# Linear-attention tail: scaled outputs of two PSUM banks moved to SBUF, vector finish order retuned, last output matmuls handed to the next phase

A Trainium2 kernel in raw Bass, reviewed for correctness before it was run.

## The reference

~~~python
import numpy as np
import jax
import jax.numpy as jnp
def _softmax(x, axis=-1):
    return jax.nn.softmax(x, axis=axis)
def _gelu(x):
    return jax.nn.gelu(x, approximate=True)
def _silu(x):
    return jax.nn.silu(x)
def _sigmoid(x):
    return jax.nn.sigmoid(x)
def _layernorm(x, axis=-1, eps=1e-05):
    m = jnp.mean(x, axis=axis, keepdims=True)
    v = jnp.var(x, axis=axis, keepdims=True)
    return (x - m) / jnp.sqrt(v + eps)
def _scatter_add(tgt, idx, src, axis=0):
    return tgt.at[idx].add(src)
def _segment_sum(src, seg, n):
    return jax.ops.segment_sum(src, seg, n)
kernel_name = 'mk_seq_postln_d1_jaxref_r4_85837c'
def setup_inputs(seed: int=0):
    np.random.seed(seed)
    _w = jnp.asarray
    def _L0_attn_setup():
        import jax, jax.numpy as jnp
        import numpy as np
        H = 256
        NH = 16
        L = 4
        B = 4
        N = 512
        EPS_LN = 1e-12
        def gelu(x):
            return jax.nn.gelu(x, approximate=False)
        def layernorm(x, g, b):
            m = jnp.mean(x, axis=-1, keepdims=True)
            v = jnp.mean((x - m) ** 2, axis=-1, keepdims=True)
            return (x - m) / jnp.sqrt(v + EPS_LN) * g + b
        def conv1d_grouped(x, w, b, groups):
            y = jax.lax.conv_general_dilated(x, w, window_strides=(1,), padding=[(2, 2)], dimension_numbers=('NCH', 'OIH', 'NCH'), feature_group_count=groups)
            return y + b[None, :, None]
        def rope(x):
            b, n, c = x.shape
            half = c // 2
            inv = 1.0 / 10000.0 ** (jnp.arange(0, c, 2, dtype=jnp.float32) / c)
            freqs = jnp.arange(n, dtype=jnp.float32)[:, None] * inv[None, :]
            freqs = jnp.repeat(freqs, 2, axis=-1)
            cos, sin = (jnp.cos(freqs), jnp.sin(freqs))
            xp = x.reshape(b, n, half, 2)
            xr = jnp.stack([-xp[..., 1], xp[..., 0]], axis=-1).reshape(b, n, c)
            return x * cos + xr * sin
        def linear_attention(x, Wq, bq, Wk, bk, Wv, bv, g, bb):
            b, n, c = x.shape
            hd = c // NH
            q = gelu(x @ Wq + bq) + 0.21
            k = gelu(x @ Wk + bk) + 0.21
            v = x @ Wv + bv
            q_r = rope(q)
            k_r = rope(k)
            to_h = lambda t: t.reshape(b, n, NH, hd).transpose(0, 2, 1, 3)
            q, k, v, q_r, k_r = map(to_h, (q, k, v, q_r, k_r))
            kmean = jnp.mean(k, axis=2, keepdims=True)
            z = 1.0 / (jnp.einsum('bhnd,bhmd->bhnm', q, kmean) + 1e-06)
            kv = jnp.einsum('bhnd,bhne->bhde', k_r, v) / n
            out = jnp.einsum('bhnd,bhde->bhne', q_r, kv) * z
            out = out.transpose(0, 2, 1, 3).reshape(b, n, c)
            return layernorm(out + x, g, bb)
        key = jax.random.key(seed)
        ks = jax.random.split(key, 10)
        s = 0.02
        r = lambda k, sh: jax.random.normal(k, sh, dtype=jnp.float32) * s
        d = {}
        d['x'] = jax.random.normal(ks[0], (B, N, H), dtype=jnp.float32)
        d['conv1_w'] = r(ks[1], (4 * H, 1, 5))
        d['conv1_b'] = jnp.zeros((4 * H,), jnp.float32)
        d['conv2_w'] = r(ks[2], (H, 4, 5))
        d['conv2_b'] = jnp.zeros((H,), jnp.float32)
        d['ln0_g'] = jnp.ones((H,), jnp.float32)
        d['ln0_b'] = jnp.zeros((H,), jnp.float32)
        d['Wq'] = r(ks[3], (L, H, H))
        d['bq'] = jnp.zeros((L, H), jnp.float32)
        d['Wk'] = r(ks[4], (L, H, H))
        d['bk'] = jnp.zeros((L, H), jnp.float32)
        d['Wv'] = r(ks[5], (L, H, H))
        d['bv'] = jnp.zeros((L, H), jnp.float32)
        d['lnA_g'] = jnp.ones((L, H), jnp.float32)
        d['lnA_b'] = jnp.zeros((L, H), jnp.float32)
        d['W1'] = r(ks[6], (H, 4 * H))
        d['b1'] = jnp.zeros((4 * H,), jnp.float32)
        d['W2'] = r(ks[7], (4 * H, H))
        d['b2'] = jnp.zeros((H,), jnp.float32)
        d['ln2_g'] = jnp.ones((H,), jnp.float32)
        d['ln2_b'] = jnp.zeros((H,), jnp.float32)
        return d
    _L0_attn_in = _L0_attn_setup()
    def _L0_ffn_setup():
        import jax, jax.numpy as jnp
        import numpy as np
        TOP_K = 32
        TEMPERATURE = 1.0
        PARAM_SCALE = 0.02
        def _compose_weight(logits, A, B):
            vals, idx = jax.lax.top_k(logits, TOP_K)
            w = jax.nn.softmax(vals / TEMPERATURE)
            A_sel = A[idx]
            B_sel = B[idx]
            return jnp.einsum('k,kir,kro->io', w, A_sel, B_sel)
        key = jax.random.key(seed)
        ks = jax.random.split(key, 7)
        B, S, D, F, P, R = (2, 256, 256, 1024, 64, 64)
        x = jax.random.normal(ks[0], (B, S, D), dtype=jnp.float32)
        fc1_A = jax.random.normal(ks[1], (P, D, R), dtype=jnp.float32) * PARAM_SCALE
        fc1_B = jax.random.normal(ks[2], (P, R, F), dtype=jnp.float32) * PARAM_SCALE
        fc2_A = jax.random.normal(ks[3], (P, F, R), dtype=jnp.float32) * PARAM_SCALE
        fc2_B = jax.random.normal(ks[4], (P, R, D), dtype=jnp.float32) * PARAM_SCALE
        fc1_logits = jax.random.normal(ks[5], (P,), dtype=jnp.float32)
        fc2_logits = jax.random.normal(ks[6], (P,), dtype=jnp.float32)
        return {'x': x, 'fc1_A': fc1_A, 'fc1_B': fc1_B, 'fc2_A': fc2_A, 'fc2_B': fc2_B, 'fc1_logits': fc1_logits, 'fc2_logits': fc2_logits}
    _L0_ffn_in = _L0_ffn_setup()
    _d = {'L0_attn_x': _L0_attn_in['x'], 'L0_attn_conv1_w': _L0_attn_in['conv1_w'], 'L0_attn_conv1_b': _L0_attn_in['conv1_b'], 'L0_attn_conv2_w': _L0_attn_in['conv2_w'], 'L0_attn_conv2_b': _L0_attn_in['conv2_b'], 'L0_attn_ln0_g': _L0_attn_in['ln0_g'], 'L0_attn_ln0_b': _L0_attn_in['ln0_b'], 'L0_attn_Wq': _L0_attn_in['Wq'], 'L0_attn_bq': _L0_attn_in['bq'], 'L0_attn_Wk': _L0_attn_in['Wk'], 'L0_attn_bk': _L0_attn_in['bk'], 'L0_attn_Wv': _L0_attn_in['Wv'], 'L0_attn_bv': _L0_attn_in['bv'], 'L0_attn_lnA_g': _L0_attn_in['lnA_g'], 'L0_attn_lnA_b': _L0_attn_in['lnA_b'], 'L0_attn_W1': _L0_attn_in['W1'], 'L0_attn_b1': _L0_attn_in['b1'], 'L0_attn_W2': _L0_attn_in['W2'], 'L0_attn_b2': _L0_attn_in['b2'], 'L0_attn_ln2_g': _L0_attn_in['ln2_g'], 'L0_attn_ln2_b': _L0_attn_in['ln2_b'], 'L0_ffn_fc1_A': _L0_ffn_in['fc1_A'], 'L0_ffn_fc1_B': _L0_ffn_in['fc1_B'], 'L0_ffn_fc2_A': _L0_ffn_in['fc2_A'], 'L0_ffn_fc2_B': _L0_ffn_in['fc2_B'], 'L0_ffn_fc1_logits': _L0_ffn_in['fc1_logits'], 'L0_ffn_fc2_logits': _L0_ffn_in['fc2_logits']}
    _x0 = _d['L0_attn_x']
    _d['L0_attn_x'] = jax.random.normal(jax.random.fold_in(jax.random.key(seed), 1), (8, 1024, 256), dtype=_x0.dtype)
    del _x0
    return _d
def reference(L0_attn_x, L0_attn_conv1_w, L0_attn_conv1_b, L0_attn_conv2_w, L0_attn_conv2_b, L0_attn_ln0_g, L0_attn_ln0_b, L0_attn_Wq, L0_attn_bq, L0_attn_Wk, L0_attn_bk, L0_attn_Wv, L0_attn_bv, L0_attn_lnA_g, L0_attn_lnA_b, L0_attn_W1, L0_attn_b1, L0_attn_W2, L0_attn_b2, L0_attn_ln2_g, L0_attn_ln2_b, L0_ffn_fc1_A, L0_ffn_fc1_B, L0_ffn_fc2_A, L0_ffn_fc2_B, L0_ffn_fc1_logits, L0_ffn_fc2_logits):
    def _L0_attn_ref(x, conv1_w, conv1_b, conv2_w, conv2_b, ln0_g, ln0_b, Wq, bq, Wk, bk, Wv, bv, lnA_g, lnA_b, W1, b1, W2, b2, ln2_g, ln2_b):
        import jax, jax.numpy as jnp
        import numpy as np
        H = 256
        NH = 16
        L = 4
        B = 4
        N = 512
        EPS_LN = 1e-12
        def gelu(x):
            return jax.nn.gelu(x, approximate=False)
        def layernorm(x, g, b):
            m = jnp.mean(x, axis=-1, keepdims=True)
            v = jnp.mean((x - m) ** 2, axis=-1, keepdims=True)
            return (x - m) / jnp.sqrt(v + EPS_LN) * g + b
        def conv1d_grouped(x, w, b, groups):
            y = jax.lax.conv_general_dilated(x, w, window_strides=(1,), padding=[(2, 2)], dimension_numbers=('NCH', 'OIH', 'NCH'), feature_group_count=groups)
            return y + b[None, :, None]
        def rope(x):
            b, n, c = x.shape
            half = c // 2
            inv = 1.0 / 10000.0 ** (jnp.arange(0, c, 2, dtype=jnp.float32) / c)
            freqs = jnp.arange(n, dtype=jnp.float32)[:, None] * inv[None, :]
            freqs = jnp.repeat(freqs, 2, axis=-1)
            cos, sin = (jnp.cos(freqs), jnp.sin(freqs))
            xp = x.reshape(b, n, half, 2)
            xr = jnp.stack([-xp[..., 1], xp[..., 0]], axis=-1).reshape(b, n, c)
            return x * cos + xr * sin
        def linear_attention(x, Wq, bq, Wk, bk, Wv, bv, g, bb):
            b, n, c = x.shape
            hd = c // NH
            q = gelu(x @ Wq + bq) + 0.21
            k = gelu(x @ Wk + bk) + 0.21
            v = x @ Wv + bv
            q_r = rope(q)
            k_r = rope(k)
            to_h = lambda t: t.reshape(b, n, NH, hd).transpose(0, 2, 1, 3)
            q, k, v, q_r, k_r = map(to_h, (q, k, v, q_r, k_r))
            kmean = jnp.mean(k, axis=2, keepdims=True)
            z = 1.0 / (jnp.einsum('bhnd,bhmd->bhnm', q, kmean) + 1e-06)
            kv = jnp.einsum('bhnd,bhne->bhde', k_r, v) / n
            out = jnp.einsum('bhnd,bhde->bhne', q_r, kv) * z
            out = out.transpose(0, 2, 1, 3).reshape(b, n, c)
            return layernorm(out + x, g, bb)
        b, n, c = x.shape
        h = x.transpose(0, 2, 1)
        h = conv1d_grouped(h, conv1_w, conv1_b, c)
        h = gelu(h)
        h = conv1d_grouped(h, conv2_w, conv2_b, c)
        h = h.transpose(0, 2, 1)
        h = layernorm(h + x, ln0_g, ln0_b)
        for i in range(Wq.shape[0]):
            h = linear_attention(h, Wq[i], bq[i], Wk[i], bk[i], Wv[i], bv[i], lnA_g[i], lnA_b[i])
        f = gelu(h @ W1 + b1) @ W2 + b2
        return layernorm(f + h, ln2_g, ln2_b)
    def _L0_ffn_ref(x, fc1_A, fc1_B, fc2_A, fc2_B, fc1_logits, fc2_logits):
        import jax, jax.numpy as jnp
        import numpy as np
        TOP_K = 32
        TEMPERATURE = 1.0
        PARAM_SCALE = 0.02
        def _compose_weight(logits, A, B):
            vals, idx = jax.lax.top_k(logits, TOP_K)
            w = jax.nn.softmax(vals / TEMPERATURE)
            A_sel = A[idx]
            B_sel = B[idx]
            return jnp.einsum('k,kir,kro->io', w, A_sel, B_sel)
        W1 = _compose_weight(fc1_logits, fc1_A, fc1_B)
        W2 = _compose_weight(fc2_logits, fc2_A, fc2_B)
        h = jax.nn.gelu(jnp.einsum('bsd,df->bsf', x, W1))
        return jnp.einsum('bsf,fd->bsd', h, W2)
    x = L0_attn_x
    x = _layernorm(x + _L0_attn_ref(x, L0_attn_conv1_w, L0_attn_conv1_b, L0_attn_conv2_w, L0_attn_conv2_b, L0_attn_ln0_g, L0_attn_ln0_b, L0_attn_Wq, L0_attn_bq, L0_attn_Wk, L0_attn_bk, L0_attn_Wv, L0_attn_bv, L0_attn_lnA_g, L0_attn_lnA_b, L0_attn_W1, L0_attn_b1, L0_attn_W2, L0_attn_b2, L0_attn_ln2_g, L0_attn_ln2_b), axis=-1)
    x = _layernorm(x + _L0_ffn_ref(x, L0_ffn_fc1_A, L0_ffn_fc1_B, L0_ffn_fc2_A, L0_ffn_fc2_B, L0_ffn_fc1_logits, L0_ffn_fc2_logits), axis=-1)
    return x
_drawn_inputs = setup_inputs
def setup_inputs(seed=0):
    import zlib
    import numpy as np
    out = dict(_drawn_inputs(seed))
    spreads = {'L0_attn_conv1_b': (0.0, 0.8),
     'L0_attn_conv2_b': (0.0, 0.1),
     'L0_attn_ln0_g': (1.0, 0.2),
     'L0_attn_ln0_b': (0.0, 0.1),
     'L0_attn_bq': (0.0, 0.8),
     'L0_attn_bk': (0.0, 0.8),
     'L0_attn_bv': (0.0, 0.1),
     'L0_attn_lnA_g': (1.0, 0.2),
     'L0_attn_lnA_b': (0.0, 0.1),
     'L0_attn_b1': (0.0, 0.454),
     'L0_attn_b2': (0.0, 0.1),
     'L0_attn_ln2_g': (1.0, 0.2),
     'L0_attn_ln2_b': (0.0, 0.1)}
    factors = {'L0_attn_conv1_w': 8.0,
     'L0_attn_conv2_w': 8.0,
     'L0_attn_Wq': 8.0,
     'L0_attn_Wk': 8.0,
     'L0_ffn_fc1_A': 8.0,
     'L0_ffn_fc1_B': 8.0,
     'L0_ffn_fc2_A': 8.0,
     'L0_ffn_fc2_B': 8.0,
     'L0_ffn_fc1_logits': 8.0,
     'L0_ffn_fc2_logits': 8.0}
    for name, (base, spread) in spreads.items():
        noise = np.random.default_rng([zlib.crc32(name.encode()), seed]).standard_normal(out[name].shape)
        drawn = base * np.exp(spread * noise) if base else spread * noise
        out[name] = jnp.asarray(drawn.astype(out[name].dtype))
    for name, factor in factors.items():
        out[name] = (out[name] * factor).astype(out[name].dtype)
    return out
~~~

## The kernel before

This version passed the check below.

Parts that the change does not touch are left out, as marked.

~~~python
import math
from collections import namedtuple
import concourse.bass as bass
from concourse import mybir
from contextlib import ExitStack
F32 = mybir.dt.float32
F32R = mybir.dt.float32r
I32 = mybir.dt.int32
ALU = mybir.AluOpType
ACT = mybir.ActivationFunctionType
X = mybir.AxisListType.X
P = 128
class Waits:
    def __init__(self, eng):
        self.eng, self.reached = eng, {}
    def wait_ge(self, sem, value):
        if value > self.reached.get(sem, 0):
            self.eng.wait_ge(sem, value)
            self.reached[sem] = value
def mm3(e, out, hi_lo, moving, start, stop):
    (wh, wl), (xh, xl) = hi_lo, moving
    e.matmul(out, wh, xh, start=start, stop=False)
# ... lines 23 to 27 left out
def conv_phase(nc, x, bands1, bands2, conv1_b, conv2_b, eye, u0, comp, tri, w_col, picks, prep, keep, place, sems, stack,
               d_u0, load_tables, load_tables_q):
    PAIRS, _, width = x.shape
    S = 4
    CP = bands1.shape[1] // (2 * P)
    COLS = width // CP - 1
    G = COLS // 2
    MT = G // P
    H = 32 * CP
    ROWS = 4
    HID = 6
    TILES = 2 * MT * S
    STEPS = PAIRS * CP
    PARTS = 4
    LAG = 2
    WARM = 12
    ctx = ExitStack()
    with ctx:
        sb = lambda n, s, d=F32: stack.enter_context(nc.sbuf_tensor(n, s, d))
        pb = lambda n, s: ctx.enter_context(nc.psum_tensor(n, s, F32))
        sem = lambda n: sems.enter_context(nc.semaphore("conv_" + n))
# ... lines 49 to 76 left out
        FIRST = [0, 1, 3, 5, CP]
# ... lines 78 to 82 left out
        GROUPS = TILES // S
        HALVES = 2 * GROUPS
# ... lines 85 to 91 left out
        def measure(e, w, q, half):
            g = half // 2
            w.wait_ge(s_y, CP * (q + 1))
            for s in range(2 * (half % 2), 2 * (half % 2) + 2):
                t = S * g + s
# ... lines 97 to 182 left out
        def tensor(e, first, second):
            w = Waits(e)
            def conv1(n):
                l, cp = n // CP % 2, n % CP
                w.wait_ge(d_x[l][part_of(cp)], 16 * (n // CP // 2 + 1))
                w.wait_ge(d_band1[part_of(cp)], 2 * 16 if part_of(cp) else 16)
                for second in range(2):
                    for half in range(2):
# ... lines 191 to 200 left out
            def conv2(n):
                cp, r = n % CP, n % 2
                w.wait_ge(s_edges, n + 1)
                w.wait_ge(d_band2[part_of(cp)], 2 * 16 if part_of(cp) else 16)
                w.wait_ge(s_convT, n)
                for d in range(2):
# ... lines 207 to 210 left out
            def to_tokens(n):
                w.wait_ge(d_eye, 16)
                w.wait_ge(rank.s_v, rank.ROW + 1)
                w.wait_ge(s_convT, n + 1)
                w.wait_ge(s_y, n)
                for t in range(2 * MT):
                    m = e.transpose(back_ps[:, t, :], convT[:, n % 2, t * P:(t + 1) * P], identity[:, :])
# ... lines 218 to 263 left out
        def vector(e, first):
# ... lines 265 to 272 left out
            def keep_rows(n):
                q, cp = n // CP, n % CP
                w.wait_ge(s_back, n + 1)
                w.wait_ge(s_ln, TILES * (q - 1))
                e.tensor_copy(y[q % 2][:, :, cp, :], back_ps[:, :, :]).then_inc(s_y, 1)
            e.memset(convT[:, :, 0:P], 0.0).then_inc(s_idle, 1)
            rank.vector(e)
# ... lines 280 to 295 left out
        class last:
# ... lines 297 to 309 left out
            def scalar(e, w, g):
                w.wait_ge(s_off, g + 1)
                w.wait_ge(d_h[2 * g // GROUPS], 16 * (PAIRS - 1))
                for s in range(S):
                    t = S * g + s
                    e.activation(h[:, t, :].rearrange("p (a c) -> p a c", c=8), token_tile(PAIRS - 1, g, s), ACT.Identity,
                                 bias=offset[:, t:t + 1], scale=rstd[:, t:t + 1]).then_inc(s_ln_last, 1)
            @staticmethod
            def sync(e, w, b):
# ... lines 319 to 323 left out
class Rank:
    def __init__(self, nc, place, sems, comp, tri, w_col, picks, rows_ps, picks_ps):
        self.comp, self.tri, self.w_col, self.picks = comp, tri, w_col, picks
        self.rows_ps, self.picks_ps = rows_ps, picks_ps
        N = self.N = comp["logits"].shape[1] // 2
        K = self.K = picks.shape[1] // 2
# ... lines 330 to 334 left out
        sem = lambda n: sems.enter_context(nc.semaphore("rank_" + n))
# ... lines 336 to 356 left out
    LESS_TOP, PLACES, ROW = 9, 14, 16
# ... lines 358 to 403 left out
    def tensor(self, e):
        K = self.K
# ... lines 406 to 410 left out
class Prep:
# ... lines 412 to 417 left out
    def allocate(self, nc, place, sems, ps, rows_ps):
        sem = lambda n: sems.enter_context(nc.semaphore("prep_" + n))
        L = self.L
# ... lines 421 to 438 left out
    def gpsimd(self, e, l):
# ... lines 440 to 446 left out
        i.then_inc(self.s_hi, 1)
    def gpsimd_load(self, e, l, to, done):
        e.wait_ge(self.d_out, 16 * (self.L if l else 1))
        e.dma_start(to[:, :, :, :], self.w_split[l:l + 1].rearrange("l p (a c n) -> (l p) a c n", a=2,
                                                                    c=self.CB)).then_inc(done, 16)
# ... lines 452 to 462 left out
    def tensor(self, e):
        CB, H, L = self.CB, self.H, self.L
# ... lines 465 to 478 left out
    def tensor_columns(self, e, identity):
        L = self.L
# ... lines 481 to 488 left out
    def vector_biases(self, e):
        L = self.L
# ... lines 491 to 502 left out
def attention_phase(nc, u_in, u_out, T, H, w_split, bias_qk, bias_v, keep, place, sems, stack, d_u0, d_u4, prefetch,
                    conv):
    B = u_in.shape[0]
    L = w_split.shape[0]
    TILES = T // P
    DUOS = TILES // 2
    CB = H // P
    NH = 16
    HD = H // NH
    LANES = 4
    TQ = 512
    QH = T // TQ
    HT = TILES // QH
    GR = 4
    D = P // GR
    UNITS = B * L
    PAIR = LANES * L
    RING = 4
    DEN = T // GR
    QUARTERS = P // D
    ctx = ExitStack()
    with ctx:
        sb = lambda n, s, d=F32: stack.enter_context(nc.sbuf_tensor(n, s, d))
        pb = lambda n, s: ctx.enter_context(nc.psum_tensor(n, s, F32))
        sem = lambda n: sems.enter_context(nc.semaphore("att_" + n))
        y_rows = [place[f"yB{s}"] for s in range(LANES)]
        kr, qc, qs, gT, v, gain, shift, kv_mask, mean_mask = (
            place[n] for n in ("kr", "qc", "qs", "gT", "v", "gain", "shift", "kv_mask", "mean_mask"))
        w_all = [keep["w_first"], keep["w_second"]]
        cos_k, sin_k, cos_q, sin_q = (place[n] for n in ("cos_k", "sin_k", "cos_q", "sin_q"))
# ... lines 533 to 550 left out
        offset = sb("offset", [P, 2, TILES])
        big = [pb(f"big{i}", [P, 512]) for i in range(GR)]
        ring = [pb(f"ring{i}", [P, 512]) for i in range(RING)]
        d_un, d_w = keep["d_un"], keep["d_w"]
        d_k, d_q, d_consts, d_rows = (keep[n] for n in ("d_k", "d_q", "d_masks", "d_rows"))
        d_sent = d_u4
        s_memset, s_hT, s_hi, s_lo, s_mul, s_res = (sem(n) for n in ("memset", "hT", "hi", "lo", "mul", "res"))
        s_k, s_gk, s_kt, s_ks, s_kr, d_qr = (sem(n) for n in ("k", "gk", "kt", "ks", "kr", "d_qr"))
        s_q, s_gelu, s_gq, s_qr, s_qd, s_v, s_vs = (sem(n) for n in ("q", "gelu", "gq", "qr", "qd", "v", "vs"))
        s_ksum, s_km, s_den, s_dens, s_dent, s_z = (sem(n) for n in ("ksum", "km", "den", "dens", "dent", "z"))
        s_kv, s_kvm, s_kvw = (sem(n) for n in ("kv", "kvm", "kvw"))
        s_out, s_turned, s_scaled, s_y = (sem(n) for n in ("out", "turned", "scaled", "y"))
        s_stats, s_mom, s_var, s_rstd, s_off, s_unit = (sem(n) for n in ("stats", "mom", "var", "rstd", "off", "unit"))
        lane = lambda n: n % LANES
        layer = lambda n: n // LANES % L
        y_of = lambda n: y_rows[lane(n)]
        batch_of = lambda n: n // PAIR * LANES + lane(n)
        rows_of = lambda a, b: a[b:b + 1].rearrange("a p (t c) -> (a p) t c", c=H)
        half = lambda x: slice(x * TQ, (x + 1) * TQ)
        quarter = lambda q, j: q.rearrange("p (a c) -> p a c", a=TILES)[:, :, D * j:D * j + D]
        table_q = lambda t, db, x: t[:, db, half(x)]
        TURN = ([("k", b) for b in range(4)] + [("kt", u) for u in range(4)] + [("q", 0), ("q", 1)] +
                [("q", 2), ("q", 3), ("den", 0), ("kv", 0)])
        place = {name: k for k, name in enumerate(TURN)}
        turn_of = lambda n, kind, b: len(TURN) * n + place[kind, b]
        ring_of = lambda n, kind, b: ring[turn_of(n, kind, b) % RING]
        emptied_by = {"k": (s_gk, 4), "kt": (s_ks, 4), "q": (s_gq, 4), "den": (s_z, 1), "kv": (s_kvw, 1)}
        def ring_empty(n, kind, b):
            k = turn_of(n, kind, b) - RING
            if k < 0:
                return conv.free["ring"][k]
            m, (before, i) = k // len(TURN), TURN[k % len(TURN)]
            if before == "q" and i >= 2:
                return s_qd, 2 * m + i - 1
            done, per = emptied_by[before]
            return done, per * m + i + 1
        def sync(e, then):
            w = Waits(e)
            firsts = [n for n in range(UNITS) if layer(n) == 0]
            def load_u(k):
                w.wait_ge(s_mul, 2 * firsts[k - 1] + 2)
# ... lines 592 to 602 left out
            load_u(1)
            for n in range(UNITS - 2):
                if n >= LANES and layer(n - LANES) == L - 1:
                    store(n - LANES)
                if layer(n) == 0 and n >= 1:
                    k = firsts.index(n) + 1
                    if k < len(firsts):
# ... lines 610 to 612 left out
            w.wait_ge(s_mul, 2 * firsts[-1] + 2)
            w.wait_ge(s_v, 4 * (UNITS - LANES))
            prefetch(e, (0, 1, 2))
            store(UNITS - 4)
            w.wait_ge(s_ks, 4 * UNITS)
            prefetch(e, (3, 4, 5))
            then(e)
        def gpsimd(e, then):
            w = Waits(e)
            conv.gpsimd(e)
# ... lines 623 to 636 left out
            def residual(n):
                y = y_of(n)
                src = u_next if layer(n) == 0 else y
                w.wait_ge(d_rows, 2 * 16)
                before = batch_of(n) - LANES
# ... lines 642 to 653 left out
            def rotate_q(n, x, db):
# ... lines 655 to 658 left out
                e.tensor_tensor(qc[:, db, cols], gT[:, db, cols], table_q(cos_q, db, x), ALU.mult)
                e.tensor_tensor(qs[:, db, cols], gT[:, db, cols], table_q(sin_q, db, x), ALU.mult).then_inc(s_qr, 1)
            def sum_q(n):
                w.wait_ge(s_qr, 2 * n + 2)
                w.wait_ge(s_qd, 2 * n + 2)
                for a in range(2):
                    e.dma_start(flat(qc)[a::2, :], flat(qs)[1 - a::2, :], accum_op=ALU.add).then_inc(d_qr, 16)
            def invert(n):
                two = n % 2
# ... lines 668 to 672 left out
                e.tensor_tensor(offset[:, two, :], minus_mean[:, :], rstd[:, two, :], ALU.mult).then_inc(s_off, 1)
            for n in range(UNITS):
                if lane(n) == 0 and 2 <= n // LANES + 1 < B // LANES * L:
                    load_w(n // LANES + 1)
                residual(n)
# ... lines 678 to 685 left out
                if n >= 2:
                    invert(n - 2)
            then(e, lambda g: invert(UNITS - 2 + g))
        def tensor(e, then):
            w = Waits(e)
# ... lines 691 to 694 left out
            def turn_u(n, x):
                src = u_next if layer(n) == 0 else y_of(n)
                if layer(n) == 0:
                    w.wait_ge(d_un, 16 * (batch_of(n) + 1))
                else:
                    w.wait_ge(s_unit, 8 * (n - LANES) + 4 * x + 4)
                for cb in range(CB):
                    bank = big[2 * x + cb]
                    w.wait_ge(s_vs, 4 * (n - 1) + 2 * x + cb + 1)
                    for t in range(HT):
# ... lines 705 to 707 left out
            def project(n, x, kind, db):
                b = 2 * x + db
                wt = weights(n, (H if kind == "k" else 0) + db * P, P)
                bank = ring_of(n, kind, b)
                w.wait_ge(*ring_empty(n, kind, b))
                w.wait_ge(s_lo, 4 * n + 2 * x + 2)
                for cb in range(CB):
                    m = mm3(e, bank[:, :], wt[cb], (hT_hi[:, cb, half(x)], hT_lo[:, cb, half(x)]), cb == 0, cb == CB - 1)
                m.then_inc(s_k if kind == "k" else s_q, 1)
            def turn_k(n, u):
                bank = ring_of(n, "kt", u)
                w.wait_ge(s_gk, 4 * n + 2 * (u // 2) + 2)
                w.wait_ge(*ring_empty(n, "kt", u))
                for t in range(2):
                    for db in range(CB):
                        m = e.transpose(bank[:, t * H + db * P:t * H + (db + 1) * P],
                                        gkT[:, db, (2 * u + t) * P:(2 * u + t + 1) * P], identity[:, :])
                m.then_inc(s_kt, 1)
            def values(n, u):
                wt = weights(n, 2 * H, H)
                w.wait_ge(s_y, 4 * (n - 1) + u + 1)
                w.wait_ge(s_lo, 4 * n + 4)
                for t in range(2):
                    tok = slice((2 * u + t) * P, (2 * u + t + 1) * P)
                    for cb in range(CB):
                        m = mm3(e, big[u][:, t * H:(t + 1) * H], (hT_hi[:, cb, tok], hT_lo[:, cb, tok]), wt[cb],
                                cb == 0, cb == CB - 1)
                m.then_inc(s_v, 1)
            def denominators(n):
                bank = ring_of(n, "den", 0)
                w.wait_ge(*ring_empty(n, "den", 0))
                w.wait_ge(s_gq, 4 * n + 4)
                w.wait_ge(s_km, n + 1)
                for db in range(CB):
                    for j in range(GR):
                        m = e.matmul(bank[D * j:D * j + D, 0:DEN], kmb[:, db, :], quarter(gT[:, db, :], j),
                                     start=db == 0, stop=db == CB - 1)
                m.then_inc(s_den, 1)
            def key_value(n):
# ... lines 747 to 749 left out
                for db in range(CB):
                    for u in range(DUOS):
                        w.wait_ge(s_kr, 4 * n + u + 1)
                        w.wait_ge(s_vs, 4 * n + u + 1)
                        for t in range(2):
                            for i in range(GR):
                                ch = t * H + db * P + D * i
                                m = e.matmul(bank[D * i:D * i + D, db * (D + 1):(db + 1) * (D + 1)],
                                             kr[:, u, ch:ch + D], v[:, 2 * u + t, CB * i + db, :],
                                             start=u == 0 and t == 0, stop=u == DUOS - 1 and t == 1)
                m.then_inc(s_kv, 1)
            def outputs(n):
                w.wait_ge(d_qr, 2 * 16 * (n + 1))
                w.wait_ge(s_kvw, n + 1)
                if n + 1 < UNITS:
                    w.wait_ge(s_lo, 4 * (n + 1) + 4)
                else:
                    w.wait_ge(s_vs, 4 * n + 4)
                for db in range(CB):
                    for j in range(QUARTERS):
                        for i in range(GR):
                            ch = slice(D * i, D * i + D)
                            out = big[i][D * j:D * j + D, :].rearrange("p (a d c) -> p a d c", a=TILES, d=CB)[:, :, db, :]
                            m = e.matmul(out, kv[ch, db, :], quarter(qc[ch, db, :], j), start=True, stop=True)
                m.then_inc(s_out, 1)
            conv.tensor(e, lambda: turn_u(0, 0), lambda: turn_u(0, 1))
            for n in range(UNITS):
                if n >= 1:
                    key_value(n - 1)
                    turn_u(n, 1)
                project(n, 0, "k", 0)
                project(n, 0, "k", 1)
                project(n, 1, "k", 0)
                project(n, 1, "k", 1)
                turn_k(n, 0)
                turn_k(n, 1)
                if n >= 1:
                    outputs(n - 1)
                turn_k(n, 2)
                turn_k(n, 3)
                for x in range(QH):
                    for db in range(CB):
                        project(n, x, "q", db)
                for u in range(DUOS):
                    values(n, u)
                if n + 1 < UNITS:
                    turn_u(n + 1, 0)
                denominators(n)
            key_value(UNITS - 1)
            outputs(UNITS - 1)
            then(e, lambda: None)
        def scalar(e, then):
            w = Waits(e)
            def split_u(n, x):
                for cb in range(CB):
                    w.wait_ge(s_hT, 4 * n + 2 * x + cb + 1)
                    w.wait_ge(s_v, 4 * (n - 1) + 2 * x + 2)
                    e.activation(hT_hi[:, cb, half(x)], big[2 * x + cb][:, :], ACT.Copy).then_inc(s_hi, 1)
            def gelu_k(n, x):
                for db in range(CB):
                    at = (layer(n) * 2 + 1) * CB + db
                    w.wait_ge(s_k, 4 * n + 2 * x + db + 1)
                    w.wait_ge(s_kt, 4 * (n - 1) + 2 * x + 2)
                    w.wait_ge(s_ksum, n)
                    w.wait_ge(s_memset, 1)
                    e.activation(gkT[:, db, half(x)], ring_of(n, "k", 2 * x + db)[:, :], ACT.Gelu,
                                 bias=bias_qk[:, at:at + 1], accum_out=k_sums[:, db, x:x + 1]).then_inc(s_gk, 1)
            def k_mean(n):
                w.wait_ge(s_ksum, n + 1)
                w.wait_ge(s_den, n)
                w.wait_ge(d_consts, 2 * 16)
                for db in range(CB):
                    k = e.activation(kmb[:, db, :], mean_mask[:, db, :], ACT.Copy, scale=km[:, db:db + 1])
                k.then_inc(s_km, 1)
            def gelu_q(n, x):
# ... lines 825 to 833 left out
            def copy_v(n, u):
                w.wait_ge(s_v, 4 * n + u + 1)
                w.wait_ge(s_kv, n)
                e.activation(v[:, 2 * u:2 * u + 2, :, 0:D].rearrange("p t g c -> p (t g) c"),
                             big[u][:, :].rearrange("p (g c) -> p g c", c=D), ACT.Copy).then_inc(s_vs, 1)
            def unit(n, o):
                y, two = y_of(n), n % 2
                w.wait_ge(s_off, n + 1)
                e.activation(y[:, o, :], y[:, o, :], ACT.Identity, bias=offset[:, two, o:o + 1],
                             scale=rstd[:, two, o:o + 1]).then_inc(s_unit, 1)
            def spread(n):
                w.wait_ge(s_mom, 8 * n + 8)
                w.wait_ge(s_off, n)
                w.wait_ge(s_memset, 1)
                e.activation(minus_mean[:, :], moments[:, :, 0], ACT.Copy, scale=-1.0)
                e.activation(var_eps[:, :], moments[:, :, 1], ACT.Identity, bias=epsilon[:, 0:1]).then_inc(s_var, 1)
            def shift_den(n):
# ... lines 851 to 855 left out
            wait_free(w, conv.free["biases"])
            for n in range(UNITS):
                if n >= 1:
                    shift_den(n - 1)
# ... lines 860 to 873 left out
                for u in range(DUOS):
                    copy_v(n, u)
                if n + 1 < UNITS:
                    split_u(n + 1, 0)
            shift_den(UNITS - 1)
            def last(g):
                n = UNITS - 3 + g // 2
                for o in range(4 * (g % 2), 4 * (g % 2) + 4):
                    unit(n, o)
                if g % 2:
# ... lines 884 to 886 left out
                    e.dma_start(rows_of(u_out, b), y_of(n)[:, :, :]).then_inc(d_sent[b % 2], 16)
            then(e, last, lambda g: spread(UNITS - 2 + g))
        def vector(e, then):
            w = Waits(e)
            def split_u(n, x):
                for cb in range(CB):
                    w.wait_ge(s_hi, 4 * n + 2 * x + cb + 1)
                    e.tensor_tensor(hT_lo[:, cb, half(x)], big[2 * x + cb][:, :], hT_hi[:, cb, half(x)].bitcast(F32),
                                    ALU.subtract).then_inc(s_lo, 1)
            def rotate_k(n, u):
# ... lines 897 to 905 left out
                                       ALU.add, ALU.mult).then_inc(s_ks, 1)
            def k_mean(n):
                w.wait_ge(s_gk, 4 * n + 4)
                w.wait_ge(s_km, n)
                e.tensor_reduce(km[:, :], k_sums[:, :, :], X, ALU.add).then_inc(s_ksum, 1)
            def rotate_q(n, db):
                g, cols = ring_of(n, "q", 2 + db)[:, :], half(1)
                w.wait_ge(s_gq, 4 * n + 3 + db)
                w.wait_ge(s_out, n)
                w.wait_ge(d_q, 2 * 16)
                e.scalar_tensor_tensor(qc[:, db, cols], g, 0.21, table_q(cos_q, db, 1), ALU.add, ALU.mult)
                e.scalar_tensor_tensor(qs[:, db, cols], g, 0.21, table_q(sin_q, db, 1), ALU.add, ALU.mult).then_inc(s_qd, 1)
            def turn(n, i):
                w.wait_ge(s_out, n + 1)
                e.transpose(big[i][:, :], big[i][:, :]).then_inc(s_turned, 1)
            def scale(n, i):
                out = big[i][:, :].rearrange("p (a n d) -> p a n d", a=TILES, d=HD)
                zb = z[:, :, 4 * i:4 * i + 4].unsqueeze(3).broadcast_to([P, TILES, 4, HD])
                w.wait_ge(s_turned, 4 * n + i + 1)
                w.wait_ge(s_z, n + 1)
                e.tensor_tensor(out, out, zb, ALU.mult).then_inc(s_scaled, 1)
            def add_h(n, i):
                heads = y_of(n)[:, :, 64 * i:64 * i + 64]
                w.wait_ge(s_scaled, 4 * n + i + 1)
                w.wait_ge(s_res, 2 * n + 2)
                e.tensor_tensor(heads, big[i][:, :].rearrange("p (a m) -> p a m", a=TILES), heads, ALU.add).then_inc(s_y, 1)
            def measure(n, g):
                y = y_of(n)
                w.wait_ge(s_y, 4 * n + 4)
                for a in range(HT * g, HT * g + HT):
                    e.bn_stats(stats[:, a, :], y[:, a, :]).then_inc(s_stats, 1)
                w.wait_ge(s_var, n)
                for a in range(HT * g, HT * g + HT):
                    w.wait_ge(s_stats, 8 * n + a + 1)
                    e.bn_aggr(moments[:, a, :], stats[:, a, :]).then_inc(s_mom, 1)
            def invert(n):
                bank = ring_of(n, "den", 0)
                w.wait_ge(s_dens, n + 1)
                e.transpose(bank[:, 0:DEN], bank[:, 0:DEN]).then_inc(s_dent, 1)
                w.wait_ge(s_dent, n + 1)
                w.wait_ge(s_scaled, 4 * n)
                e.reciprocal(z[:, :, :], bank[:, 0:DEN].rearrange("p (a n) -> p a n", a=TILES)[:, :, 0:NH]).then_inc(s_z, 1)
            def key_value(n):
                bank = ring_of(n, "kv", 0)
                sums = bank[:, 0:CB * (D + 1)].rearrange("p (c n) -> p c n", c=CB)
                masked = bank[:, P:P + CB * D].rearrange("p (c n) -> p c n", c=CB)
                w.wait_ge(s_kv, n + 1)
                w.wait_ge(d_consts, 2 * 16)
                w.wait_ge(s_kvw, n)
                e.tensor_scalar(kr_sum[:, :], sums[:, :, D], 1.0 / T, None, ALU.mult)
                e.tensor_tensor(masked, sums[:, :, 0:D], kv_mask[:, :, :], ALU.mult).then_inc(s_kvm, 1)
                w.wait_ge(s_kvm, n + 1)
                w.wait_ge(s_out, n)
                for db in range(CB):
                    at = (layer(n) * CB + db) * D
                    k = e.scalar_tensor_tensor(kv[:, db, :], bias_v[:, at:at + D], kr_sum[:, db:db + 1], masked[:, db, :],
                                               ALU.mult, ALU.add)
                k.then_inc(s_kvw, 1)
            FINISH = [[(turn, 0)], [(turn, 1), (scale, 0)], [(add_h, 0), (turn, 2)], [(scale, 1), (add_h, 1)],
                      [(turn, 3), (scale, 2)], [(add_h, 2), (scale, 3)], [(add_h, 3)]]
            def finish(n, k):
                for step, i in FINISH[k]:
                    step(n, i)
            conv.vector(e, lambda: split_u(0, 0))
            wait_free(w, conv.free["biases"])
            for n in range(UNITS):
                if n >= 1:
                    invert(n - 1)
                    key_value(n - 1)
                split_u(n, 1)
                if n >= 2:
                    measure(n - 2, 0)
                    measure(n - 2, 1)
                if n == 0:
                    conv.last.vector(e, w, 0)
                    conv.last.vector(e, w, 1)
                rotate_k(n, 0)
                k_mean(n)
                for u in range(1, DUOS):
                    rotate_k(n, u)
                    if n >= 1 and u < 3:
                        finish(n - 1, u - 1)
                if n >= 1:
                    for k in range(2, 7):
                        finish(n - 1, k)
                if n == 0:
                    for half_group in range(2, 2 * conv.last.groups):
                        conv.last.vector(e, w, half_group)
                for db in range(CB):
                    rotate_q(n, db)
                if n + 1 < UNITS:
                    split_u(n + 1, 0)
            invert(UNITS - 1)
            key_value(UNITS - 1)
            def last(k):
                if k in (0, 1):
                    measure(UNITS - 2, k)
                elif k < 9:
                    finish(UNITS - 1, k - 2)
                else:
                    measure(UNITS - 1, k - 9)
            then(e, last)
        free = {"hT": [(s_v, 4 * UNITS)], "gkT, kc": [(s_kt, 4 * UNITS), (s_kr, 4 * UNITS)],
                "tables of q": [(s_qr, 2 * UNITS), (s_qd, 2 * UNITS)], "ring": [(s_kvw, UNITS)], "masks": [(s_kvw, UNITS), (s_km, UNITS)], "big": [(s_y, 4 * UNITS)],
                "all": [(s_unit, 8 * UNITS)] + [(d, 16 * (B // 2)) for d in d_sent]}
        return Programs(sync, gpsimd, tensor, scalar, vector, free)
def ffn_phase(nc, x, u_in, out, w1, b1, w2, rows2, comp, identity, w_col, picks, place, sems, before, early,
              d_early, d_consts, d_u4, x1_at, y_at):
    B, T, H = x.shape
    F = w1.shape[1] // (H // P)
    CB, FB = H // P, F // P
    LANES = 2
    TOK = T // LANES
    TILES = TOK // P
    GEL = 5
    RING = 6
    B2, GAIN, SHIFT, H_GAIN, H_SHIFT = range(5)
    ctx = ExitStack()
    with ctx:
        sb = lambda n, s, d=F32: ctx.enter_context(nc.sbuf_tensor(n, s, d))
        sem = lambda n: sems.enter_context(nc.semaphore("ffn_" + n))
# ... lines 1027 to 1099 left out
        pb = lambda n, s: ctx.enter_context(nc.psum_tensor(n, s, F32))
# ... lines 1101 to 1121 left out
        PHASES = [(0, 0), (0, 1), (1, 0), (1, 1)]
# ... lines 1123 to 1127 left out
        TAKES = FB + TILES
# ... lines 1129 to 1135 left out
        ALL_BUT_LAST, LAST = (0, TILES - 1), (TILES - 1, TILES)
        def sync(e):
            compose.sync(e)
            w = Waits(e)
            def load_h(i):
                w.wait_ge(d_u4[i % 2], 16 * (i // 2 + 1))
                for s in range(LANES):
                    w.wait_ge(s_y, tile_no(i - 1, 0, s, TILES))
                    e.dma_start(rows(hs[s]), pick(h_rows, i, s)).then_inc(d_h[s], 16)
            def load_x(i):
# ... lines 1146 to 1168 left out
        def tensor(e, last):
# ... lines 1170 to 1223 left out
            TURN_AT = 5
# ... lines 1225 to 1233 left out
        def scalar(e, last, spread):
            w = Waits(e)
            def split_a(i, k, s):
                for cb in range(CB):
                    w.wait_ge(s_aT_ps, block_no(i, k, s, cb) + 1)
                    w.wait_ge(s_up, piece_no(i, k, s, 0) - (2 * FB if k else 2 * FB) + FB)
                    e.activation(aT[s][0][:, cb, :], turn[cb][:, :], ACT.Copy).then_inc(s_aT_hi, 1)
            def gelu(i, k, s):
                w.wait_ge(s_b1, 1)
                for fb in range(FB):
# ... lines 1244 to 1246 left out
                    e.activation(gel[:, n % GEL, :], bank_of(i, k, s, fb)[:, :], ACT.Gelu if k == 0 else ACT.Gelu_apprx_tanh,
                                 bias=b1s[:, fb:fb + 1] if k == 0 else 0.0).then_inc(s_gelu, 1)
            compose.scalar(e, last, spread, lambda: split_a(0, 0, 0))
            w.wait_ge(s_w_lo, 2)
# ... lines 1251 to 1260 left out
        def gpsimd(e, last):
# ... lines 1262 to 1269 left out
            def residual(i, s):
                w.wait_ge(d_h[s], 16 * (i + 1))
                w.wait_ge(s_aT_ps, block_no(i, 0, s, CB))
                e.tensor_tensor(hs[s][:, :, :], hs[s][:, :, :], rows(H_GAIN), ALU.mult).then_inc(s_scaled, 1)
                w.wait_ge(s_scaled, LANES * i + s + 1)
                e.tensor_tensor(hs[s][:, :, :], hs[s][:, :, :], rows(B2), ALU.add).then_inc(s_res, 1)
            def invert(i, which, s):
# ... lines 1277 to 1294 left out
            for a, b in (ALL_BUT_LAST, LAST):
                w.wait_ge(s_var, norm_no(B - 1, 2, 1) + (1 if b < TILES else 2))
                e.tensor_tensor(rstd[:, 1, a:b], var_eps[:, 1, a:b], minus_half[:, a:b], ALU.pow).then_inc(s_rstd, 1)
        def vector(e, last):
# ... lines 1299 to 1313 left out
            def evict(i, k, s):
# ... lines 1315 to 1323 left out
                for t in range(TILES):
                    w.wait_ge(s_main, tile_no(i, k, s, t) + 1)
                    e.tensor_tensor(y[s][:, t, :], bank_of(i, k, s, FB + t)[:, H:2 * H], y[s][:, t, :], ALU.add).then_inc(s_y, 1)
            def measure(i, which, s, eps):
                n = norm_no(i, which, s)
                if which == 1:
                    w.wait_ge(s_sum, LANES * i + s + 1)
                else:
                    w.wait_ge(s_y, tile_no(i, which // 2, s, TILES))
                for t in range(TILES):
                    e.bn_stats(stats[:, s, t, :], y[s][:, t, :]).then_inc(s_stats, 1)
# ... lines 1335 to 1372 left out
            def last_tiles(i, s, eps):
                n = norm_no(i, 2, s)
                w.wait_ge(s_ln1, LANES * TILES * i + TILES * (s + 1))
                for a, b in (ALL_BUT_LAST, LAST):
                    for t in range(a, b):
                        w.wait_ge(s_down, tile_no(i, 1, s, t) + 1)
                        e.tensor_tensor(y[s][:, t, :], bank_of(i, 1, s, FB + t)[:, 0:H], x1[s][:, t, :], ALU.add).then_inc(s_y, 1)
                        w.wait_ge(s_y, tile_no(i, 1, s, t) + 1)
                        e.bn_stats(stats[:, s, t, :], y[s][:, t, :]).then_inc(s_stats, 1)
                        w.wait_ge(s_stats, TILES * n + t + 1)
# ... lines 1383 to 1416 left out
def load_half(e, comp, picks, f, j, half, to, done):
    src = comp["AB" + str(f + 1)]
    N, R, K = src.shape[0], src.shape[1], picks.shape[1] // 2
    at = f * K + 2 * j + half
    chosen = e.value_load(picks[0:1, at:at + 1], min_val=0, max_val=N - 1)
    e.dma_start(to[half::2, :], src[bass.ds(chosen, 1)].rearrange("a r n -> (a r) n")).then_inc(done, 16)
def compose_phase(nc, up, down, comp, w_col, picks, place, sems, before, first, early, d_early):
    K = picks.shape[1] // 2
    DUOS = K // 2
    SPLIT = 3
    RAW = len(early)
    ctx = ExitStack()
    with ctx:
        pb = lambda n, s: ctx.enter_context(nc.psum_tensor(n, s, F32))
        sem = lambda n: sems.enter_context(nc.semaphore("comp_" + n))
        WIDTH = comp["AB1"].shape[2]
        D_IN = [up[0].shape[0] * up[0].shape[1], down[0].shape[0] * down[0].shape[1]]
        D_OUT = [up[0].shape[2], down[0].shape[2]]
# ... lines 1435 to 1452 left out
        FINISH = {2: 0, 4: 1, 5: 2, 6: 3, 7: 4, 9: 5, 10: 6, 11: 7, 12: 8, 13: 9, 15: 10}
        UNITS_AT = {3: 0, 5: 1, 8: 2, 10: 3, 18: 4, 19: 5}
        SPREAD_AT = {6: 0, 16: 1}
        FIRST_AT = {22: 0, 25: 1}
        TAKE_AT = DUOS + 7
        BIAS_AT = DUOS + 10
        ROWS_AT = len(duos) - 3
# ... lines 1460 to 1471 left out
        def tensor(e, last, rows):
            w = Waits(e)
            def multiply(n, between=None):
                f, j = duos[n]
                q = n % SPLIT
                A, B = (hi[:, q, A_cols(f)], lo[:, q, A_cols(f)]), (hi[:, q, B_cols(f)], lo[:, q, B_cols(f)])
# ... lines 1478 to 1490 left out
            for n in range(len(duos)):
                if n == DUOS:
                    w.wait_ge(s_zero, 1)
                    wait_free(w, before.free["big"])
                    for i in range(4):
                        e.matmul(acc[1][i][:, :], zero[:, 0:P], zero[:, :], start=True, stop=False)
# ... lines 1497 to 1568 left out
def overlay(nc, stack, place, uses):
    for use in uses:
        own = stack if use is uses[-1] else ExitStack()
        for name, shape, kind in use:
            place[name] = own.enter_context(nc.sbuf_tensor(name, shape, kind))
        if own is not stack:
            own.close()
def build(nc, t):
    comp = {n: t[n] for n in ("logits", "logit_col", "index", "AB1", "AB2")}
    K = comp["index"].shape[1] - 1
    L = t["wqkv"].shape[0]
    B, T, H = t["x"].shape
    TILES, CB, CP = T // P, H // P, H // 32
    with ExitStack() as ctx:
        sb = lambda n, s, d=F32: ctx.enter_context(nc.sbuf_tensor(n, s, d))
        sem = lambda n: ctx.enter_context(nc.semaphore(n))
# ... lines 1585 to 1611 left out
        layers.enter_context(nc.sbuf_tensor("second_start", [P, 32], F32))
# ... lines 1613 to 1663 left out
def layout(inputs):
# ... lines 1665 to 1667 left out
    H = x.shape[2]
    c1, c2 = f("conv1_w"), f("conv2_w")
    d = {"x": x}
    B, T = x.shape[:2]
# ... lines 1672 to 1689 left out
    d["bias1"] = np.ascontiguousarray(np.tile(bias1, (4, 1)))
# ... lines 1691 to 1694 left out
    L = f("Wq").shape[0]
# ... lines 1696 to 1708 left out
    sign = np.tile(np.array([-1, 1], np.float32), H // 2)
# ... lines 1710 to 1716 left out
    d["kv_mask"] = np.tile(same / np.float32(T), (1, 2))
    d["head_block"] = np.tile(same, (1, 2))
# ... lines 1719 to 1730 left out
    d["index"] = np.concatenate([n[:, None], np.tile(n[None, :32], (64, 1))], axis=1)
# ... lines 1732 to 1734 left out
def kernel(**inputs):
# ... lines 1736 to 1741 left out
    for name, a in layout(inputs).items():
        arrays[f"in_{name}"] = a
        t[name] = nc.dram_tensor(f"in_{name}", a.shape, _mybir.dt.from_np(a.dtype), kind="ExternalInput").ap()
    shape = inputs["L0_attn_x"].shape
    t["out"] = nc.dram_tensor("out_0", shape, _mybir.dt.float32, kind="ExternalOutput").ap()
    rows = (shape[0], 128, shape[1] * shape[2] // 128)
    t["u0"] = nc.dram_tensor("u0", rows, _mybir.dt.float32, kind="Internal").ap()
    t["w_split"] = nc.dram_tensor("w_split", (*t["wqkv"].shape[:2], 2 * t["wqkv"].shape[2]), _mybir.dt.float32,
                                  kind="Internal").ap()
    t["u4"] = nc.dram_tensor("u4", rows, _mybir.dt.float32, kind="Internal").ap()
# ... lines 1752 to 1755 left out
~~~

## The change

The change releases PSUM banks `big[2]` and `big[3]` earlier in each attention unit. For these two, `scale` writes its product into the idle second half of `qs`, and `add_h` reads it from there, so `values` of the next unit need wait only for `s_scaled`. The vector engine's finish steps are reordered so that most dependent pairs have another instruction between them. The last unit's `outputs` becomes the tensor engine's `last` callback, so composing the FFN weights can start before it.

~~~diff
--- before.py
+++ after.py
@@ -568,8 +568,10 @@
         rows_of = lambda a, b: a[b:b + 1].rearrange("a p (t c) -> (a p) t c", c=H)
         half = lambda x: slice(x * TQ, (x + 1) * TQ)
         quarter = lambda q, j: q.rearrange("p (a c) -> p a c", a=TILES)[:, :, D * j:D * j + D]
         table_q = lambda t, db, x: t[:, db, half(x)]
+        HELD = 2
+        apart = lambda i: qs[:, i - HELD, half(1)]
         TURN = ([("k", b) for b in range(4)] + [("kt", u) for u in range(4)] + [("q", 0), ("q", 1)] +
                 [("q", 2), ("q", 3), ("den", 0), ("kv", 0)])
         place = {name: k for k, name in enumerate(TURN)}
         turn_of = lambda n, kind, b: len(TURN) * n + place[kind, b]
@@ -724,9 +726,12 @@
                                         gkT[:, db, (2 * u + t) * P:(2 * u + t + 1) * P], identity[:, :])
                 m.then_inc(s_kt, 1)
             def values(n, u):
                 wt = weights(n, 2 * H, H)
-                w.wait_ge(s_y, 4 * (n - 1) + u + 1)
+                if u < HELD:
+                    w.wait_ge(s_y, 4 * (n - 1) + u + 1)
+                else:
+                    w.wait_ge(s_scaled, 4 * (n - 1) + u + 1)
                 w.wait_ge(s_lo, 4 * n + 4)
                 for t in range(2):
                     tok = slice((2 * u + t) * P, (2 * u + t + 1) * P)
                     for cb in range(CB):
@@ -795,10 +800,9 @@
                 if n + 1 < UNITS:
                     turn_u(n + 1, 0)
                 denominators(n)
             key_value(UNITS - 1)
-            outputs(UNITS - 1)
-            then(e, lambda: None)
+            then(e, lambda: outputs(UNITS - 1))
         def scalar(e, then):
             w = Waits(e)
             def split_u(n, x):
                 for cb in range(CB):
@@ -920,16 +924,18 @@
                 e.transpose(big[i][:, :], big[i][:, :]).then_inc(s_turned, 1)
             def scale(n, i):
                 out = big[i][:, :].rearrange("p (a n d) -> p a n d", a=TILES, d=HD)
                 zb = z[:, :, 4 * i:4 * i + 4].unsqueeze(3).broadcast_to([P, TILES, 4, HD])
+                to = out if i < HELD else apart(i).rearrange("p (a n d) -> p a n d", a=TILES, d=HD)
                 w.wait_ge(s_turned, 4 * n + i + 1)
                 w.wait_ge(s_z, n + 1)
-                e.tensor_tensor(out, out, zb, ALU.mult).then_inc(s_scaled, 1)
+                e.tensor_tensor(to, out, zb, ALU.mult).then_inc(s_scaled, 1)
             def add_h(n, i):
                 heads = y_of(n)[:, :, 64 * i:64 * i + 64]
+                sums = big[i][:, :] if i < HELD else apart(i)
                 w.wait_ge(s_scaled, 4 * n + i + 1)
                 w.wait_ge(s_res, 2 * n + 2)
-                e.tensor_tensor(heads, big[i][:, :].rearrange("p (a m) -> p a m", a=TILES), heads, ALU.add).then_inc(s_y, 1)
+                e.tensor_tensor(heads, sums.rearrange("p (a m) -> p a m", a=TILES), heads, ALU.add).then_inc(s_y, 1)
             def measure(n, g):
                 y = y_of(n)
                 w.wait_ge(s_y, 4 * n + 4)
                 for a in range(HT * g, HT * g + HT):
@@ -960,10 +966,10 @@
                     at = (layer(n) * CB + db) * D
                     k = e.scalar_tensor_tensor(kv[:, db, :], bias_v[:, at:at + D], kr_sum[:, db:db + 1], masked[:, db, :],
                                                ALU.mult, ALU.add)
                 k.then_inc(s_kvw, 1)
-            FINISH = [[(turn, 0)], [(turn, 1), (scale, 0)], [(add_h, 0), (turn, 2)], [(scale, 1), (add_h, 1)],
-                      [(turn, 3), (scale, 2)], [(add_h, 2), (scale, 3)], [(add_h, 3)]]
+            FINISH = [[(turn, 0)], [(turn, 1), (scale, 0)], [(turn, 2), (add_h, 0)], [(scale, 1), (add_h, 1)],
+                      [(turn, 3), (scale, 2)], [(scale, 3), (add_h, 2)], [(add_h, 3)]]
             def finish(n, k):
                 for step, i in FINISH[k]:
                     step(n, i)
             conv.vector(e, lambda: split_u(0, 0))
@@ -982,12 +988,12 @@
                 rotate_k(n, 0)
                 k_mean(n)
                 for u in range(1, DUOS):
                     rotate_k(n, u)
-                    if n >= 1 and u < 3:
-                        finish(n - 1, u - 1)
+                    if n >= 1 and u == 1:
+                        finish(n - 1, 0)
                 if n >= 1:
-                    for k in range(2, 7):
+                    for k in range(1, 7):
                         finish(n - 1, k)
                 if n == 0:
                     for half_group in range(2, 2 * conv.last.groups):
                         conv.last.vector(e, w, half_group)
~~~

## The check

The check is the build for the chip, then a run in the instruction-level simulator with its race detector on. The run must end, and the outputs must be finite and agree with the reference within bounds. The ways it can end:

A. it passes
B. a data race: two accesses to the same memory (SBUF, PSUM or DRAM) that nothing orders, a PSUM bank conflict among them
C. a semaphore race: a wait that different increments can meet, or an increment or clear that is not ordered with a wait and can change what the wait sees
D. deadlock or hang: instructions wait on each other for ever, whether the build finds the cycle, the simulator stops, or the run times out
E. NaN or inf turns up in an output or on the way
F. wrong values: finite, but they differ from the reference by more than the check allows
G. a read of memory that was never written or still holds another tile's data, or an access out of bounds
H. the build refuses the kernel: no space, an operand or instruction that the hardware rules do not allow, or a check of the builder such as low-precision accumulation
I. the chip stops the program with an error

## The review, before the run

**`big[2]`, `big[3]`.** The chain per unit is `outputs(n-1)`, `turn`, `scale`, `values(n,u)`, `copy_v`, `turn_u(n+1)`. For u of 2 or 3, `scale` is now the last reader, because `add_h` takes `apart(i)`. `values` waits `s_scaled >= 4*(n-1)+u+1`. Scales are issued 0, 1, 2, 3 in the new `FINISH` and only the vector engine increments `s_scaled`, so that value means `scale(n-1,u)` is complete. At n = 0 the bound is at most 0 and no wait is emitted. Banks 0 and 1 keep `s_y`, and adds are still issued 0, 1, 2, 3. Safe.

**`qs[:, 0:2, 512:1024]`, first use.** `rotate_q(n)` on vector writes it, and the accumulate DMA of `sum_q(n)` reads it. `scale(n,2)` then overwrites it. It follows `turn`, which waits `s_out >= n+1`, and `outputs(n)` waits `d_qr >= 32*(n+1)`. The DMA has therefore finished. The `s_qr` count of two per unit fits gpsimd writing only the first half of the columns, which is disjoint. Safe.

**`qs`, read back.** `add_h` waits `s_scaled >= 4n+i+1`, which orders the same-engine read after write. Safe.

**`qs`, next overwrite: least trust.** `add_h(n,2)` and `add_h(n,3)` read `qs`. `rotate_q(n+1,0)` and `rotate_q(n+1,1)` then write the same bytes on the same engine. Their waits are `s_gq >= 4(n+1)+3+db`, `s_out >= n+1` and `d_q`. None of these implies `s_y >= 4n+4`, so only the vector queue's order protects this write after read.

The older code names such same-engine hazards: `w.wait_ge(s_scaled, 4 * n)` stands before `z` is rewritten, and `w.wait_ge(s_kvw, n)` before `kr_sum`. The Trainium skill's page "VectorE: DVE Perf Modes" measures staleness for read after write, not for write after read. Real data should be right. Whether the race detector accepts program order here cannot be read from the code. If it does not, this pair is the first report.

**DMA of the next unit.** `sum_q(n+1)` waits `s_qd >= 2(n+1)+2`, which comes after both rotations and so after the adds in vector order. Safe.

**Finish order and progress.** `finish(n-1,0)` follows `rotate_k(n,1)`, and steps 1 to 6 follow `rotate_k(n,3)`. The turns need `s_out >= n`. `outputs(n-1)` sits after `turn_k(n,1)` and needs nothing from these steps. The q projections need ring slots freed by `s_ks`, which comes before finish steps 1 to 6. There is no cycle in the main loop.

**Deferred `outputs(UNITS-1)`.** Its waits on `d_qr`, `s_kvw` and `s_vs` are on work issued before the hand-over, assuming the hidden gpsimd lines issue every `sum_q` inside the loop. Compose appears to use the ring banks for its first 16 duos. It waits `before.free["big"]` at `n == DUOS`, so `last` must be called before that. Vector reaches `finish(UNITS-1,0)` at compose step 5, so the call must also come early enough for that step. The call site is not shown, which leaves a small hang risk.

**Memory reuse at the tail.** `free["big"]` is `s_y >= 4*UNITS`, which now also covers the last reads of `qs`. No free key short of "big" and "all" would have covered the old DMA read of `qs`, so nothing is likely to take it earlier.

**Shapes and operand rules.** `apart(i)` is [128, 512]. With a = 8 and d = 16 it splits to 8 x 4 x 16, and `add_h` views it as 8 x 64. `scale` has one PSUM input. `add_h` has two SBUF inputs, both starting at partition 0. Safe if `qs` is plain fp32, which the fp32 accumulate path suggests.

**Numerics.** The product and the sum are the same fp32 operations, with a different place for the intermediate.

Chances: A 0.49, B 0.36, C 0.01, D 0.06, E 0.01, F 0.03, G 0.02, H 0.02, I 0.00.

Forecast: A

## The result

The version failed with a data race.

~~~text
RaceCondition: Single-core race (core 0)
WRITE(qs) without proper synchronization with prior op READ(qs) which is DVE instruction #308, but this WRITE is only synchronized with DVE instructions through #307.
Prior Instruction I-21441 : DVE TensorTensor wait:S[att_scaled]>=3 out=[dt.float32@yB0_set+128:[[2048, 128], [256, 8], [1, 64]]] in=[dt.float32@qs_set+512:[[2048, 128], [1, 512]], dt.float32@yB0_set+128:[[2048, 128], [256, 8], [1, 64]]] op=AluOpType.add  update:S[att_y]++1
Current Instruction I-21446 : DVE TensorScalarPtr out=[dt.float32@qs_set+512:[[2048, 128], [1, 512]]] in=[dt.float32@ring0_set:[[512, 128], [1, 512]], 0.21, dt.float32@sin_q_set+512:[[2048, 128], [1, 512]]] op0=AluOpType.add reverse0=False op1=AluOpType.mult reverse1=False apply_transpose=False is_tensor_scalar_addr=False is_scalar_tensor_tensor=True is_tensor_tensor_scan=False negate_second_output=False  update:S[att_qd]++1
~~~

## The repair

A later version passed the same check. Against the failing version:

~~~diff
--- before.py
+++ after.py
@@ -910,18 +910,19 @@
                                        ALU.add, ALU.mult).then_inc(s_ks, 1)
             def k_mean(n):
                 w.wait_ge(s_gk, 4 * n + 4)
                 w.wait_ge(s_km, n)
                 e.tensor_reduce(km[:, :], k_sums[:, :, :], X, ALU.add).then_inc(s_ksum, 1)
             def rotate_q(n, db):
                 g, cols = ring_of(n, "q", 2 + db)[:, :], half(1)
                 w.wait_ge(s_gq, 4 * n + 3 + db)
                 w.wait_ge(s_out, n)
+                w.wait_ge(s_y, 4 * (n - 1) + HELD + db + 1)
                 w.wait_ge(d_q, 2 * 16)
                 e.scalar_tensor_tensor(qc[:, db, cols], g, 0.21, table_q(cos_q, db, 1), ALU.add, ALU.mult)
                 e.scalar_tensor_tensor(qs[:, db, cols], g, 0.21, table_q(sin_q, db, 1), ALU.add, ALU.mult).then_inc(s_qd, 1)
             def turn(n, i):
                 w.wait_ge(s_out, n + 1)
                 e.transpose(big[i][:, :], big[i][:, :]).then_inc(s_turned, 1)
             def scale(n, i):
                 out = big[i][:, :].rearrange("p (a n d) -> p a n d", a=TILES, d=HD)
                 zb = z[:, :, 4 * i:4 * i + 4].unsqueeze(3).broadcast_to([P, TILES, 4, HD])
~~~

## Why

The change gave `qs[:, 0:2, half(1)]` a second life through `apart = lambda i: qs[:, i - HELD, half(1)]`. `scale(n, 2)` and `scale(n, 3)` now write it, and `add_h(n, 2)` and `add_h(n, 3)` read it. The next unit's `rotate_q` writes the same bytes from the same engine, but its waits were left as they were.

The report can be placed in the loop:

- The prior instruction reads `qs_set+512` into `yB0_set+128` and waits `S[att_scaled]>=3`. Column 128 is `64 * i` with i = 2, and 3 is `4 * n + i + 1` with n = 0. It is `add_h(0, 2)`.
- The current instruction writes `qs_set+512` from `ring0_set` and `sin_q_set+512`, and increments `att_qd`. `("q", 2)` is entry 10 of the 14 in `TURN`, so for n = 1 its slot is (14 + 10) % 4 = 0. It is the second instruction of `rotate_q(1, 0)`.

In queue order, vector runs `scale(0, 3)`, `add_h(0, 2)`, `add_h(0, 3)`, then the `qc` write and the `qs` write of `rotate_q(1, 0)`. The last wait before that write that proves any of these complete is the one in `add_h(0, 3)`, `s_scaled >= 4`. `scale(0, 3)` raises it. The new `FINISH` entry `[(scale, 3), (add_h, 2)]` puts that instruction directly before the read. This fits "only synchronized with DVE instructions through #307" when the read is #308; that #307 is `scale(0, 3)` is inferred from code order.

The waits of `rotate_q(1, 0)` do not reach further. `s_out >= 1` is met by `outputs(0)`, before the finish steps. `s_gq >= 7` follows a q projection. Its ring slot needs `s_ks >= 7`, which is `rotate_k(1, 2)`, also before `finish(0, 1)`. The `values` calls that wait for `s_scaled` or `s_y` come after the q projections on the tensor engine. `d_q` concerns a load.

The repair adds `w.wait_ge(s_y, 4 * (n - 1) + HELD + db + 1)` to `rotate_q`. For n = 1, db = 0 it waits for 3, the increment of `add_h(0, 2)`. For db = 1 it waits for 4, that of `add_h(0, 3)`. Adds are issued 0, 1, 2, 3, so the counts match the buffers. At n = 0 the bounds are -1 and 0 and `Waits` emits nothing. The adds stand earlier in the same queue, so the wait cannot block itself.

This is a cure: it waits for completion of the actual reader. The `qc` write did not need it and is only held along with the `qs` write.

The repair is that one line. The new `values` waits, the reordered `FINISH` and the deferred `outputs(UNITS-1)` remain in the passing version, so none is a fault under this check. For this race, the `FINISH` order matters through how far the accidental ordering reached. Under the old order, `add_h(0, 2)` would precede `scale(0, 3)` and be covered by the later wait, but the read in `add_h(0, 3)` against `rotate_q(1, 1)` would apparently still be open (not run).

Whether the db = 1 pair would also have been reported is not shown, since one race is printed.

## On a chip

Probably only the checker objects: two vector instructions stand between the read and the overwrite, and the Trainium skill's page "PSUM — Partial Sum Buffer" calls the VectorE queue strict FIFO. The page "VectorE: DVE Perf Modes" measures stale data between two vector instructions for a read after write and not for a write after read, so harm from this write after read is neither shown nor ruled out.

## The review in hindsight

The review named the exact pair: `add_h(n,2)` reading `qs`, then `rotate_q(n+1,0)` overwriting it, with no wait implying `s_y >= 4n+4`. It said this pair would be reported first if the detector did not accept program order, and it is the pair in the report. It then chose A, with B at 0.36.

The step that went wrong is "Whether the race detector accepts program order here cannot be read from the code." The evidence was three sentences earlier. `w.wait_ge(s_scaled, 4 * n)` in `invert` protects `z`, which only vector instructions in the printed code read and write. `w.wait_ge(s_kvw, n)` protects `kr_sum` in the same way. If queue order were enough, neither wait would be needed for those buffers. They point to a rule that a write after read between two vector instructions needs a wait or an explicit drain, though not conclusively: `Waits` drops the first, because `add_h(n-1, 3)` has already waited for the same value, and a passing kernel does not show what would fail without them.

The finding that only queue order protects the pair was right, but it was argued from the waits of `rotate_q` alone. Following the vector queue back to the last completion wait, `s_scaled >= 4` in `add_h(0, 3)`, shows that it covers `scale(0, 3)` and nothing after it. The reordered `FINISH` entry puts `add_h(0, 2)` just outside. "Real data should be right" answered a question about the chip, while the check also includes a race detector.

## What to carry to other kernels

When a change parks an intermediate in an idle part of an existing buffer, list every later writer of those bytes, including writers on the same engine, and give each that is not already ordered after the new reader a wait on that reader's semaphore. In this run the race detector did not accept queue order alone for a write after read on the vector engine. Existing waits written to protect buffers touched by one engine are evidence of such a rule. To find what is already covered, go back through the completion waits in the queue and see which instructions they prove finished; reordering steps can move a read outside it.
